# A change to a kernel

A Trainium2 kernel in raw Bass. Each change is traced through the code before it is run; then its result is given, and at the end why.

## The inputs

From the reference program:

~~~python
kernel_name = 'mk_seq_preln_d1_jaxref_r4_f90dc3'
~~~

The reference program's inputs, by name, type and shape:

~~~text
L0_attn_x: float32 [4, 1024, 256]
L0_attn_time_maa_k: float32 [1, 1, 256]
L0_attn_time_maa_v: float32 [1, 1, 256]
L0_attn_time_maa_r: float32 [1, 1, 256]
L0_attn_time_maa_g: float32 [1, 1, 256]
L0_attn_time_decay: float32 [16, 1]
L0_attn_time_faaaa: float32 [16, 1]
L0_attn_Wr: float32 [256, 256]
L0_attn_Wk: float32 [256, 256]
L0_attn_Wv: float32 [256, 256]
L0_attn_Wg: float32 [256, 256]
L0_attn_Wo: float32 [256, 256]
L0_attn_ln_w: float32 [256]
L0_attn_ln_b: float32 [256]
L0_ffn_gate_w: float32 [8, 256]
L0_ffn_w1: float32 [8, 256, 896]
L0_ffn_w2: float32 [8, 896, 256]
L0_ffn_w3: float32 [8, 256, 896]
~~~

## The kernel

This version passes the check below. Parts that the changes do not touch are left out, as marked.

~~~python
from contextlib import ExitStack
import numpy as np
import concourse.bass as bass
from concourse import mybir
F32 = mybir.dt.float32
F32R = mybir.dt.float32r
I32 = mybir.dt.int32
U32 = mybir.dt.uint32
ALU = mybir.AluOpType
ACT = mybir.ActivationFunctionType
AX_X = mybir.AxisListType.X
P = 128
B, T, C = 4, 1024, 256
NTOK = B * T
H = 16
N = C // H
KT = C // P
Q = P
TPS = 2
W = TPS * Q
STEPS = NTOK // W
SPB = T // W
HG = 4
NG = H // HG
GPS = TPS * NG
# ... lines 26 to 28 left out
E = 8
F = 896
FT = F // P
CAP = T * 2 // E * 5 // 4
SLOTS = B * CAP
# ... lines 34 to 39 stand in the diff
    alone = {}
    def __init__(self, const, reg=None, least=0):
        self.const, self.reg, self.least = const, reg, least
    def __sub__(self, k):
        return At(self.const - k, self.reg, self.least)
    def __add__(self, k):
        return At(self.const + k, self.reg, self.least)
    def count(self, per=1, more=0):
        v = per * self.const + more
        return v if self.reg is None else self.reg * per + v
    def wait(self, eng, sem, per=1, more=0):
        v = self.count(per, more)
        if self.reg is None:
            if v > 0:
                eng.wait_ge(sem, v)
        else:
            assert per * (self.least + self.const) + more > 0
            eng.wait_ge(sem, v)
            if eng in At.alone:
                eng.sem_inc(At.alone[eng], 1)
    def valid(self, n):
        return self.reg is not None or 0 <= self.const < n
class Chain:
    def __init__(self, eng, sem):
        self.eng, self.sem, self.n = eng, sem, 0
    def add(self, ins):
        self.n += 1
        ins.then_inc(self.sem, 1)
    def sync(self):
        self.eng.wait_ge(self.sem, self.n)
    def link(self, ins):
        self.add(ins)
        self.sync()
# ... lines 73 to 77 left out
def build(nc, x, maa, decay_row, decay_ch, u_row, wrT, wkT, wvT, wgT, woT, lnw, lnb, gateT, w1, w2, w3, out):
    disp = nc.dram_tensor("disp", [E * SLOTS, ROW], F32).ap()
    persist = ExitStack()
    with persist:
        def tensors(ctx):
            def sb(name, shape, dt=F32):
                return ctx.enter_context(nc.sbuf_tensor(name, shape, dt))
            def ps(name, shape):
                return ctx.enter_context(nc.psum_tensor(name, shape, F32))
            return sb, ps
        sems = {}
        def sem(name):
            if name not in sems:
                sems[name] = persist.enter_context(nc.semaphore(name))
            return sems[name]
        At.alone = {nc.sync: sem("sp_waited"), nc.gpsimd: sem("pool_waited")}
        sb, _ = tensors(persist)
        NW = KT * F
        whi = [[sb(f"whi0_{m}", [P, NW], F32R) for m in range(3)]]
        wlo = [[sb(f"wlo0_{m}", [P, NW], F32R) for m in range(3)]]
        wraw = [sb(f"wraw{k}", [P, NW]) for k in range(2)]
# ... lines 99 to 111 stand in the diff
    gate_sb = sb("gate_sb", [P, KT, E])
    maa_sb = sb("maa_sb", [P, 4, KT])
# ... lines 114 to 124 left out
    tri = sb("tri", [P, P])
    ones = sb("ones", [P, P])
# ... lines 127 to 134 left out
    iota_e = sb("iota_e", [P, E])
    base_i = sb("base_i", [P, E], I32)
    base = sb("base", [P, E])
    tok = sb("tok", [P, NTOK // P], I32)
# ... lines 139 to 168 left out
    row = [sb(f"row{k}", [P, TPS, ROW]) for k in range(2)]
# ... lines 170 to 172 left out
    lexp = sb("lexp", [P, TPS, E])
    lsum = sb("lsum", [P, TPS])
    lrec = sb("lrec", [P, TPS])
    top = sb("top", [P, TPS, 8])
    topi = sb("topi", [P, TPS, 8], U32)
    topf = sb("topf", [P, TPS, 2])
    hot = [[sb(f"hot{k}_{r}", [P, TPS, E]) for k in range(2)] for r in range(2)]
    took = [sb(f"took{r}", [P, TPS, E]) for r in range(2)]
    before = [sb(f"before{r}", [P, TPS, E]) for r in range(2)]
    over = sb("over", [P, TPS, E])
# ... lines 183 to 189 stand in the diff
    pK = ps("pK", [P, 512])
    pA = ps("pA", [P, KT, W])
    pB = ps("pB", [P, KT, W])
    pS = [ps(f"pS{k}", [P, HG, Q]) for k in range(2)]
# ... lines 194 to 198 left out
    p_count = pS[0][:, 0, 0:TPS * E].rearrange("p (t e) -> p t e", t=TPS)
# ... lines 200 to 203 left out
    set_dve, set_pool, set_act = sem("set_dve"), sem("set_pool"), sem("set_act")
    empty_out = sem("empty_out")
# ... lines 206 to 213 left out
    att_done, attm_ready, intra_done = sem("att_done"), sem("attm_ready"), sem("intra_done")
    ysq_ready, ssum_done, gstd_ready, yn_ready = sem("ysq_ready"), sem("ssum_done"), sem("gstd_ready"), sem("yn_ready")
    z_ready, zg_ready, wo_done = sem("z_ready"), sem("zg_ready"), sem("wo_done")
# ... lines 217 to 224 stand in the diff
    def walk(eng, step, before={}):
        for s in range(-1, SPB):
            if s in before:
                before[s]()
            step(At(s))
        with eng.Fori(SPB, STEPS - SPB + 1, SPB) as s0:
# ... lines 231 to 236 stand in the diff
        def _(sp):
            sp.dma_start(x_sb[:, 0:TPS, :], x_view[0][:, 0:TPS, :]).then_inc(x_in, 16)
            sp.dma_start(maa_sb[:], maa).then_inc(const_in, 16)
            for k in range(5):
                sp.dma_start(w_sb[k][:], weights[k].rearrange("(k p) c -> p k c", p=P)).then_inc(const_in, 16)
            for dst, src in ((gate_sb, gateT.rearrange("(k p) e -> p k e", p=P)), (lnw_sb, lnw), (lnb_sb, lnb), (u_sb, u_row)):
                sp.dma_start(dst[:], src).then_inc(const_in, 16)
            sp.wait_ge(x_in, 16)
            sp.dma_start(x_sb[:, TPS:T // P, :], x_view[0][:, TPS:, :]).then_inc(x_in, 16)
            for b in range(1, B):
                sp.wait_ge(x_in, 16 * (b + 1))
                sp.dma_start(x_sb[:, b * T // P:(b + 1) * T // P, :], x_view[b]).then_inc(x_in, 16)
            def clear_table():
                sp.wait_ge(set_pool, 3)
                for e in range(E):
                    sp.dma_start(disp[e * SLOTS:(e + 1) * SLOTS, :].rearrange("(p t) c -> p (t c)", p=P),
                                 empty[:, :, :].rearrange("p t c -> p (t c)")).then_inc(empty_out, 16)
            def step(s):
                front, post = s, s - 2
                if post.valid(STEPS):
                    post.wait(sp, x1_ready, 1, 1)
                    post.wait(sp, x1_out, 16)
                    q = post.count()
                    dst = out_view[q] if post.reg is None else out_view[bass.ds(q, 1)].rearrange("o p t c -> p (o t) c")
                    sp.dma_start(dst, x1[post.const % 2][:]).then_inc(x1_out, 16)
                if front.valid(STEPS):
                    front.wait(sp, rT_ready, 1, 1)
                    front.wait(sp, att_done, GPS)
                    if front.const == 0 and front.reg is None:
# ... lines 266 to 272 stand in the diff
            chain = Chain(pool, pool_chain)
            chain.add(nc.gpsimd.memset(ones[:], 1.0))
            chain.add(nc.gpsimd.memset(mhalf[:], -0.5))
            chain.add(nc.gpsimd.iota(lag_i[:], pattern=[[1, Q]], base=-1, channel_multiplier=-1))
            chain.add(nc.gpsimd.iota(col_i[:], pattern=[[1, Q]], base=0, channel_multiplier=0))
            chain.link(nc.gpsimd.iota(rest_i[:], pattern=[[0, 1]], base=Q - 1, channel_multiplier=-1))
            nc.gpsimd.affine_select(out=ident[:], in_=ones[:], compare_op=ALU.is_equal, fill=0.0,
                                    base=0, pattern=[[1, P]], channel_multiplier=-1).then_inc(set_pool, 1)
            def tables():
# ... lines 282 to 287 left out
                chain.add(nc.gpsimd.affine_select(out=tri[:], in_=ones[:], compare_op=ALU.is_ge, fill=0.0,
                                                  base=0, pattern=[[1, P]], channel_multiplier=-1))
                chain.sync()
                bd = blockdiag[:].rearrange("p (g n) -> p g n", n=N)
                chain.link(nc.gpsimd.affine_select(out=bd, in_=bd, compare_op=ALU.is_ge, fill=0.0,
                                                   base=0, pattern=[[-N, P // N], [0, N]], channel_multiplier=1))
                chain.link(nc.gpsimd.affine_select(out=bd, in_=bd, compare_op=ALU.is_ge, fill=0.0,
                                                   base=N - 1, pattern=[[N, P // N], [0, N]], channel_multiplier=-1))
                chain.reset()
                pool.wait_ge(set_act, 2)
                nc.gpsimd.affine_select(out=dmask[:], in_=dmask[:], compare_op=ALU.is_gt, fill=0.0,
                                        base=0, pattern=[[0, H], [1, Q]], channel_multiplier=-1).then_inc(set_pool, 1)
            def empty_rows():
                chain.link(nc.gpsimd.memset(empty[:], 0.0))
                chain.add(nc.gpsimd.tensor_copy(empty[:, :, ROW - 1].bitcast(I32), empty_i[:]))
# ... lines 303 to 314 stand in the diff
                    chain.link(nc.gpsimd.tensor_scalar(var1[:], mv1[:, :, 1], LN_EPS, None, ALU.add))
                    nc.gpsimd.tensor_tensor(rstd1[:], var1[:], mhalf[:, 0:TPS], ALU.pow).then_inc(rstd1_ready, 1)
                if front.valid(STEPS):
# ... lines 318 to 320 left out
                    pool.wait_ge(set_pool, 1)
# ... lines 322 to 325 left out
                if post.valid(STEPS):
                    post.wait(pool, stat2_ready, 1, 1)
                    pool.wait_ge(set_pool, 1)
                    chain.link(nc.gpsimd.tensor_scalar(var2[:], mv2[:, :, 1], LN_EPS, None, ALU.add))
                    nc.gpsimd.tensor_tensor(rstd2[:], var2[:], mhalf[:, 0:TPS], ALU.pow).then_inc(rstd2_ready, 1)
                if front.valid(STEPS):
                    front.wait(pool, intra_done, GPS)
                    front.wait(pool, rT_ready, 1, 1)
# ... lines 334 to 353 stand in the diff
                nc.scalar.dma_start(dst[:], src).then_inc(decay_in, 16)
            act.wait_ge(decay_in, 32)
# ... lines 356 to 363 left out
            nc.scalar.activation(sdecay[:], lam_ch[:], ACT.Exp, scale=float(Q)).then_inc(set_act, 1)
            def step(s):
                front, att, post, send = s, s - 1, s - 2, s - 3
                if front.valid(STEPS):
# ... lines 368 to 370 left out
                    nc.scalar.copy(xT[front.const % 2][:, :, 1:], pX[:]).then_inc(xT_ready, 1)
                if send.valid(STEPS):
                    send.wait(act, lsub_ready, 1, 1)
                    nc.scalar.activation(lexp[:], lsub[:], ACT.Exp).then_inc(lexp_ready, 1)
# ... lines 375 to 388 left out
                if front.valid(STEPS):
                    front.wait(act, proj_done[1], 1, 1)
                    front.wait(act, att_done, GPS)
                    nc.scalar.copy(kT[:], pB[:]).then_inc(kT_ready, 1)
                if post.valid(STEPS):
                    post.wait(act, x2t_done, 1, 1)
                    post.wait(act, logit_done)
                    nc.scalar.copy(x2T[:], pO_ch).then_inc(x2T_ready, 1)
                if front.valid(STEPS):
                    front.wait(act, proj_done[2], 1, 1)
                    front.wait(act, intra_done, GPS)
# ... lines 400 to 404 left out
                if att.valid(STEPS):
                    att.wait(act, yn_ready, 1, 1)
                    att.wait(act, zg_ready)
                    for k in range(KT):
# ... lines 409 to 415 stand in the diff
            dve.wait_ge(set_pool, 1)
            chain.link(nc.vector.tensor_copy(lag[:], lag_i[:]))
# ... lines 418 to 424 left out
            nc.vector.tensor_scalar(lam_row[:], lam_row[:], 1.0e30, -1.0, ALU.min, ALU.mult).then_inc(set_dve, 1)
# ... lines 426 to 429 left out
            def center_v():
# ... lines 431 to 435 left out
                nc.vector.tensor_tensor(wv4, wv4, vmean[:].unsqueeze(2).to_broadcast([P, KT * H, N]), ALU.subtract).then_inc(set_dve, 1)
                chain.reset()
            def bonus():
# ... lines 439 to 441 left out
                for h in range(H):
                    ins = nc.vector.scalar_tensor_tensor(dmask[:, h, :], ident[:], u_sb[:, h:h + 1], dmask[:, h, :],
# ... lines 444 to 451 left out
            def mixing(s, k):
                s.wait(dve, proj_done[k])
                for c in range(KT):
                    ins = nc.vector.scalar_tensor_tensor(mix[k][:, c, :], diff[:, c, :], maa_sb[:, k, c:c + 1],
                                                         xT[s.const % 2][:, c, 1:], ALU.mult, ALU.add)
                ins.then_inc(mix_ready[k], 1)
            def step(s):
                nxt, front, att, post, send = s + 1, s, s - 1, s - 2, s - 3
                par_f, par_p, par_s = front.const % 2, post.const % 2, send.const % 2
                def mask_scores(g):
                    att.wait(dve, att_done, GPS, g + 1)
                    att.wait(dve, intra_done, GPS, g - 3)
                    q = g % NG
                    nc.vector.tensor_tensor(attm[g % 4][:], pS[g % 2][:], dmask[:, q * HG:(q + 1) * HG, :],
                                            ALU.mult).then_inc(attm_ready, 1)
                def next_state(c):
# ... lines 468 to 474 left out
                    chain.link(nc.vector.tensor_tensor(kvm[:], p_kv[:, c], blockdiag[:].unsqueeze(1).to_broadcast([P, KT, P]), ALU.mult))
                    for k in range(KT):
# ... lines 477 to 488 stand in the diff
                        dve.wait_ge(x_in, 16 * (nxt_b + 2 if nxt.const else 1))
                        xa = x_sb[:, nxt.const * TPS:(nxt.const + 1) * TPS, :]
# ... lines 491 to 529 left out
                if o:
                    post.wait(dve, wo_done, 1, 1)
                    post.wait(dve, x1_out, 16, -16)
                    xs = post.count(TPS)
                    src = x_sb[:, xs:xs + TPS, :] if post.reg is None else x_sb[:, bass.ds(xs, TPS), :]
                    nc.vector.tensor_tensor(x1[par_p][:], src, pO_tok, ALU.add).then_inc(x1_ready, 1)
                    post.wait(dve, x1_ready, 1, 1)
# ... lines 537 to 540 left out
                if a:
                    for g in range(NG, GPS):
                        mask_scores(g)
                if f:
                    mixing(front, 1)
# ... lines 546 to 552 stand in the diff
                                                      rstd2[:, t:t + 1], ALU.subtract, ALU.mult)
# ... lines 554 to 589 stand in the diff
                    nc.vector.tensor_tensor(yn[:], pY[:], yn[:], ALU.mult).then_inc(yn_ready, 1)
                if f:
                    front.wait(dve, kt_done, 1, 1)
                    front.wait(dve, kv_done)
                    nc.vector.tensor_tensor(k_dec[:].rearrange("p t (h n) -> p t h n", n=N),
# ... lines 595 to 615 stand in the diff
        def _(pe):
            pe.wait_ge(set_pool, 1)
# ... lines 618 to 626 left out
            def group_norm(att, front):
# ... lines 628 to 631 left out
                for k in range(KT):
                    ins = nc.tensor.matmul(pX[:, k, :], blockdiag[:], ysq[:, k, :], start=True, stop=True)
# ... lines 634 to 641 stand in the diff
                    front.wait(pe, xT_ready)
                    for t in range(TPS):
                        for c in range(KT):
                            ins = nc.tensor.transpose(pX[:, c, t * Q:(t + 1) * Q], xn[:, t, c * P:(c + 1) * P], ident[:])
# ... lines 646 to 712 left out
                if post.valid(STEPS):
                    post.wait(pe, xn2_ready, 1, 1)
                    for t in range(TPS):
# ... lines 716 to 730 stand in the diff
                    for t in range(TPS):
                        for c in range(KT):
# ... lines 733 to 742 left out
                if post.valid(STEPS):
                    post.wait(pe, x2T_ready, 1, 1)
                    if att.valid(STEPS):
                        att.wait(pe, attm_ready, GPS, GPS)
# ... lines 747 to 752 left out
def phase_b(nc, sb, ps, ctx, sem, ident, whi, wlo, wraw, w1, w2, w3, disp, out):
    CW = max(n for _, n in CHUNKS) * P
    xtok = sb("xtok", [P, ST, ROW])
# ... lines 756 to 764 left out
    ysb = [sb(f"ysb{k}", [P, C]) for k in range(NY)]
    p1 = [ps(f"p1_{k}", [P, CW]) for k in range(2)]
# ... lines 767 to 773 stand in the diff
    weight_ready, index_ready = sem("weight_ready"), sem("index_ready")
    h_done, gated_ready, hid_ready = sem("h_done"), sem("gated_ready"), sem("hid_ready")
    hh_ready, hl_ready = sem("hh_ready"), sem("hl_ready")
    ffn_done, ysb_ready = sem("ffn_done"), sem("ysb_ready")
    added = [sem(f"added{k}") for k in range(NY)]
# ... lines 779 to 786 stand in the diff
    def pair(e):
        u = e.const % 2
        return e - u, u
    def walk(step):
        return step
# ... lines 792 to 799 left out
    def banks():
        for c, (t0, n) in enumerate(CHUNKS):
            if n * P * KT <= 512:
                yield c, range(KT), range(t0, t0 + n)
# ... lines 804 to 809 stand in the diff
    def bank_of(i, n):
        _, ks, ts = BANKS[i]
        w = len(ts) * P
        src = pt[n % 2][:, 0:len(ks) * w].rearrange("p (k s) -> p k s", k=len(ks))
        cut = (slice(None), slice(ks[0], ks[-1] + 1), slice(ts[0] * P, ts[0] * P + w))
        return src, cut
    def added_before(eng, e, more):
        even, u = pair(e)
        for r in range(NY):
            n = len(range(r, ST * u + more, NY))
            even.wait(eng, added[r], 16 * ST // NY, 16 * n)
    with nc.Block() as block:
        @block.sync
        def _(sp):
# ... lines 824 to 863 stand in the diff
                    if t == ST - 3 and (e + 1).valid(E):
                        keep_index(e + 1)
            run(pool, step)
# ... lines 867 to 880 stand in the diff
                e.wait(act, turned, TB, i + 1)
                nc.scalar.copy(xh[cut], src).then_inc(xh_ready, 1)
            def gate(e, c, f):
                k = (pair(e)[1] * HPE + c * FT + f) % 2
# ... lines 885 to 888 left out
            def hidden_hi(e, c, f):
# ... lines 890 to 895 left out
                nc.scalar.copy(hh[(u * NCH + c) % 2][:, f, 0:w], hid[k][:, 0:w]).then_inc(hh_ready, 1)
            def scale_out(e, t):
                j = ST * pair(e)[1] + t
                even, u = pair(e)
                e.wait(act, ffn_done, ST, t + 1)
                e.wait(act, weight_ready, 1, 1)
# ... lines 902 to 936 stand in the diff
                    for i in todo[:2]:
                        turn_hi(nxt, i)
# ... lines 939 to 942 left out
            def free_hidden(eng, e, c):
                n = c - 2 if c >= 2 else c - 2 + NCH
                past = e if c >= 2 else e - 1
                t0, cnt = CHUNKS[n]
                past.wait(eng, ffn_done, ST, t0 + cnt)
# ... lines 948 to 965 stand in the diff
                nc.vector.tensor_scalar(weight[e.const % 2][:], src, 1.0, None, ALU.mult).then_inc(weight_ready, 1)
                e.wait(dve, weight_ready, 1, 1)
                dve.sem_inc(rows_used, 1)
            def hidden_value(e, c, f):
# ... lines 970 to 973 left out
                nc.vector.tensor_tensor(hid[k][:, 0:w], gated[k][:, 0:w], p3[k][:, 0:w], ALU.mult).then_inc(hid_ready, 1)
            def hidden_lo(e, c, f):
# ... lines 976 to 980 left out
                nc.vector.tensor_tensor(hl[s][:, f, 0:w], hid[k][:, 0:w], hh[s][:, f, 0:w].bitcast(F32),
                                        ALU.subtract).then_inc(hl_ready, 1)
            def hidden(e, c):
                for f in range(FT):
                    hidden_value(e, c, f)
# ... lines 986 to 1004 stand in the diff
                    keep_weight(nxt)
            run(dve, step)
        @block.tensor
        def _(pe):
# ... lines 1009 to 1015 stand in the diff
                    for b, t in enumerate(ts):
                        ins = nc.tensor.transpose(src[:, a, b * P:(b + 1) * P], xtok[:, t, k * P:(k + 1) * P], ident[:])
                ins.then_inc(turned, 1)
            def up(e, c):
                u = pair(e)[1]
# ... lines 1021 to 1027 stand in the diff
                    e.wait(pe, hid_ready, HPE, c * FT + f - 1)
                    for m, dst in ((0, p1[k]), (1, p3[k])):
                        for kt in range(KT):
                            wcut = slice(kt * F + f * P, kt * F + (f + 1) * P)
# ... lines 1032 to 1036 left out
            def down(e, t):
                u = pair(e)[1]
                c = next(i for i, (t0, n) in enumerate(CHUNKS) if t0 <= t < t0 + n)
# ... lines 1040 to 1046 stand in the diff
                for f in range(FT):
                    a, b = hh[s][:, f, off:off + P], hl[s][:, f, off:off + P]
                    cut = slice(f * C, (f + 1) * C)
                    nc.tensor.matmul(py[j % 2][:, 0:C], a, hi[:, cut], start=(f == 0), stop=False)
# ... lines 1051 to 1059 left out
            def step(e):
                nxt = e + 1
# ... lines 1062 to 1082 left out
    att = "L0_attn_"
# ... lines 1084 to 1102 left out
~~~

## The check

Each version is built for the chip and then run in the instruction-level simulator with its race detector on. The run must end, and the outputs must be finite and agree with the reference within bounds. A version can fail by a data race, a semaphore race, a deadlock, NaN or inf, wrong values, a read of memory that it has not written, or a refusal by the build. The simulator fills memory that was never written with NaN and refuses most reads of bytes that still belong to an earlier tile. The race detector takes semaphore waits and drains, with what follows from them, as order. Queue order serves between TensorE's matmuls and transposes, except in the row-tile case below; on another engine it does not order a compute instruction's write after an earlier compute instruction's read, whatever the distance. It also counts as data races, when nothing orders them, two engines on one PSUM bank and 32-partition quadrant, reads included; two matmuls from different row tiles of one tiling mode into one bank and quadrant; and two Pool instructions in which different Q7 cores both read or both write the same 16 partitions, the cores being counted from each operand's start partition. A wait on an engine's compute instruction covers its earlier compute instructions. Most reads of SBUF or PSUM bytes last written under another tensor's name are refused, padding included.

## Change 1, to the kernel above

~~~diff
--- before.py
+++ after.py
@@ -34,6 +34,8 @@
 ST = SLOTS // P
 ROW = C + E + 1
 DROP = 1.0e6
+WP = 4
+WPC = KT * F // WP
 CHUNKS = [(0, 4), (4, 4), (8, 2)]
 NCH = len(CHUNKS)
 class At:
@@ -99,13 +101,17 @@
         ident = sb("ident", [P, P])
         with ExitStack() as ctx:
             phase_a(nc, *tensors(ctx), ctx, sem, ident, x, maa, decay_row, decay_ch, u_row,
-                    (wrT, wkT, wvT, wgT, woT), lnw, lnb, gateT, disp, out)
+                    (wrT, wkT, wvT, wgT, woT), lnw, lnb, gateT, disp, out, whi[0], wlo[0], wraw, (w1, w3))
         with ExitStack() as ctx:
             sb2, ps2 = tensors(ctx)
             whi.append([sb2(f"whi1_{m}", [P, NW], F32R) for m in range(3)])
             wlo.append([sb2(f"wlo1_{m}", [P, NW], F32R) for m in range(3)])
             phase_b(nc, sb2, ps2, ctx, sem, ident, whi, wlo, wraw, w1, w2, w3, disp, out)
-def phase_a(nc, sb, ps, ctx, sem, ident, x, maa, decay_row, decay_ch, u_row, weights, lnw, lnb, gateT, disp, out):
+def expert_views(w1, w3, w2):
+    return [w1.rearrange("e (k p) f -> e p k f", p=P), w3.rearrange("e (k p) f -> e p k f", p=P),
+            w2.rearrange("e (j p) c -> e p j c", p=P) if w2 is not None else None]
+def phase_a(nc, sb, ps, ctx, sem, ident, x, maa, decay_row, decay_ch, u_row, weights, lnw, lnb, gateT, disp, out,
+            whi, wlo, wraw, first_w):
     x_sb = sb("x_sb", [P, (STEPS + 1) * TPS, C])
     w_sb = [sb(f"w_sb{k}", [P, KT, C]) for k in range(5)]
     WR, WK, WV, WG, WO = w_sb
@@ -183,7 +189,7 @@
     slotf = sb("slotf", [P, TPS, E])
     pick = [sb(f"pick{k}", [P, TPS, E]) for k in range(2)]
     slot_k = sb("slot_k", [P, 2, TPS])
-    slot_i = sb("slot_i", [P, 2, TPS], I32)
+    slot_i = [sb(f"slot_i{k}", [P, 2, TPS], I32) for k in range(2)]
     mixt = sb("mixt", [P, KT, W])
     pX = ps("pX", [P, KT, W])
     pO = ps("pO", [P, 512])
@@ -217,8 +223,10 @@
     x1_ready, x1_out, stat2_ready, rstd2_ready = sem("x1_ready"), sem("x1_out"), sem("stat2_ready"), sem("rstd2_ready")
     xn2_ready, x2t_done, x2T_ready = sem("xn2_ready"), sem("x2t_done"), sem("x2T_ready")
     logit_done, lsub_ready, lexp_ready, took_ready = sem("logit_done"), sem("lsub_ready"), sem("lexp_ready"), sem("took_ready")
-    count_done, slot_ready, sent = sem("count_done"), sem("slot_ready"), sem("sent")
+    count_done, slot_ready, sent = sem("count_done"), sem("slot_ready"), [sem(f"sent{k}") for k in range(2)]
     dve_chain, pool_chain = sem("dve_chain"), sem("pool_chain")
+    w_in = [sem(f"w_in{k}") for k in range(2)]
+    whi_ready, wlo_ready = sem("whi_ready"), sem("wlo_ready")
     NCONST = 5 + 5
     x_view = x.rearrange("(b t p) c -> b p t c", b=B, p=P)
     out_view = out[0:NTOK, :].rearrange("(s t p) c -> s p t c", t=TPS, p=P)
@@ -231,6 +239,8 @@
             for j in range(SPB):
                 step(At(j, s0, SPB))
         for s in range(STEPS, STEPS + 3):
+            if s in before:
+                before[s]()
             step(At(s))
     with nc.Block() as block:
         @block.sync
@@ -266,7 +276,11 @@
                         sp.wait_ge(set_dve, 1)
                     for h in range(HPB):
                         sp.dma_start(r_heads[h * N:(h + 1) * N, :, h, :], rT[h * N:(h + 1) * N, :, :]).then_inc(heads_ready, 16)
-            walk(sp, step, {1: clear_table})
+            def first_weights():
+                for m in range(2):
+                    sp.dma_start(wraw[m][:].rearrange("p (k f) -> p k f", k=KT),
+                                 expert_views(*first_w, None)[m][0]).then_inc(w_in[m], 16)
+            walk(sp, step, {1: clear_table, STEPS: first_weights})
             sp.wait_ge(x1_out, 16 * STEPS)
         @block.gpsimd
         def _(pool):
@@ -303,12 +317,25 @@
                 chain.link(nc.gpsimd.memset(x_sb[:, STEPS * TPS:, :], 0.0))
                 chain.reset()
                 nc.gpsimd.engine_nop().then_inc(set_pool, 1)
+            def scatter(send):
+                send.wait(pool, slot_ready, 1, 1)
+                if send.reg is None and send.const == 0:
+                    pool.wait_ge(empty_out, 16 * E)
+                pool.wait_ge(set_pool, 1)
+                for k in range(2):
+                    for t in range(TPS):
+                        nc.gpsimd.indirect_dma_start(
+                            disp, bass.IndirectOffsetOnAxis(ap=slot_i[send.const % 2][:, k, t:t + 1], axis=0),
+                            row[send.const % 2][:, t, :], None,
+                            bounds_check=E * SLOTS - 1, oob_is_err=False).then_inc(sent[send.const % 2], 16)
             def step(s):
                 nxt, front, post, send = s + 1, s, s - 2, s - 3
                 if post.valid(STEPS):
                     post.wait(pool, wo_done)
                     post.wait(pool, z_ready, 1, 1)
                     nc.gpsimd.tensor_tensor(zg[:], z[:], gT[post.const % 2][:], ALU.mult).then_inc(zg_ready, 1)
+                if s.reg is None and s.const == STEPS + 1:
+                    scatter(send - 1)
                 if nxt.valid(STEPS):
                     nxt.wait(pool, stat1_ready, 1, 1)
                     pool.wait_ge(set_pool, 1)
@@ -334,20 +361,19 @@
                     nc.gpsimd.tensor_tensor(
                         r_dec[:].rearrange("p k (t i) -> p k t i", i=Q), rT[:].rearrange("p k (t i) -> p k t i", i=Q),
                         rdecay[:].unsqueeze(2).to_broadcast([P, KT, TPS, Q]), ALU.mult).then_inc(rdec_ready, 1)
-                if send.valid(STEPS):
-                    send.wait(pool, slot_ready, 1, 1)
-                    if send.reg is None and send.const == 0:
-                        pool.wait_ge(empty_out, 16 * E)
-                    pool.wait_ge(set_pool, 1)
-                    for k in range(2):
-                        for t in range(TPS):
-                            nc.gpsimd.indirect_dma_start(
-                                disp, bass.IndirectOffsetOnAxis(ap=slot_i[:, k, t:t + 1], axis=0),
-                                row[send.const % 2][:, t, :], None,
-                                bounds_check=E * SLOTS - 1, oob_is_err=False).then_inc(sent, 16)
+                if send.valid(STEPS) and s.const != STEPS:
+                    scatter(send)
+                if s.reg is None and s.const == STEPS:
+                    for m in range(2):
+                        for q in range(WP):
+                            cut = slice(q * WPC, (q + 1) * WPC)
+                            pool.wait_ge(whi_ready, WP * m + q + 1)
+                            nc.gpsimd.tensor_tensor(wlo[m][:, cut], wraw[m][:, cut], whi[m][:, cut].bitcast(F32),
+                                                    ALU.subtract).then_inc(wlo_ready, 1)
                 chain.reset()
             walk(pool, step, {0: tables, 1: empty_rows})
-            pool.wait_ge(sent, 16 * 2 * TPS * STEPS)
+            for k in range(2):
+                pool.wait_ge(sent[k], 16 * TPS * STEPS)
         @block.scalar
         def _(act):
             for dst, src in ((lam_row, decay_row), (lam_ch, decay_ch)):
@@ -409,7 +435,13 @@
                         ins = nc.scalar.activation(z[:, k, :], yn[:, k, :], ACT.Identity,
                                                    scale=lnw_sb[:, k:k + 1], bias=lnb_sb[:, k:k + 1])
                     ins.then_inc(z_ready, 1)
-            walk(act, step)
+            def first_high():
+                for m in range(2):
+                    act.wait_ge(w_in[m], 16)
+                    for q in range(WP):
+                        cut = slice(q * WPC, (q + 1) * WPC)
+                        nc.scalar.copy(whi[m][:, cut], wraw[m][:, cut]).then_inc(whi_ready, 1)
+            walk(act, step, {STEPS: first_high})
         @block.vector
         def _(dve):
             chain = Chain(dve, dve_chain)
@@ -477,12 +509,59 @@
                         ins = nc.vector.scalar_tensor_tensor(new[:, k, :], old[:, k, :], sdecay[:, k:k + 1], kvm[:, k, :],
                                                              ALU.mult, ALU.add)
                     ins.then_inc(state_ready, 1)
+                def route():
+                    send.wait(dve, lexp_ready, 1, 1)
+                    prob = row[par_s][:, :, C:C + E]
+                    chain.link(nc.vector.reduce_sum(lsum[:], lexp[:], axis=AX_X))
+                    chain.link(nc.vector.reciprocal(lrec[:], lsum[:]))
+                    ts = send.count(TPS)
+                    src = tok[:, ts:ts + TPS] if send.reg is None else tok[:, bass.ds(ts, TPS)]
+                    chain.add(nc.vector.tensor_copy(row[par_s][:, :, ROW - 1].bitcast(I32), src))
+                    chain.link(nc.vector.tensor_tensor(prob, lexp[:], lrec[:].unsqueeze(2).to_broadcast([P, TPS, E]), ALU.mult))
+                    for t in range(TPS):
+                        chain.add(nc.vector.max(top[:, t, :], prob[:, t, :]))
+                    chain.sync()
+                    for t in range(TPS):
+                        chain.add(nc.vector.max_index(topi[:, t, :], top[:, t, :], prob[:, t, :]))
+                    chain.sync()
+                    chain.link(nc.vector.tensor_copy(topf[:], topi[:, :, 0:2]))
+                    for k in range(2):
+                        chain.add(nc.vector.tensor_tensor(hot[par_s][k][:], iota_e[:].unsqueeze(1).to_broadcast([P, TPS, E]),
+                                                          topf[:, :, k:k + 1].to_broadcast([P, TPS, E]), ALU.is_equal))
+                    chain.sync()
+                    send.wait(dve, count_done)
+                    chain.link(nc.vector.tensor_tensor(took[par_s][:], hot[par_s][0][:], hot[par_s][1][:], ALU.add))
+                    nc.vector.tensor_tensor(before[par_s][:, 1, :], before[par_s][:, 0, :], took[par_s][:, 0, :],
+                                            ALU.add).then_inc(took_ready, 1)
+                    following = before[1 - par_s][:, 0, :]
+                    if send.const % SPB == SPB - 1:
+                        chain.add(nc.vector.memset(following, 0.0))
+                    else:
+                        send.wait(dve, took_ready, 1, 1)
+                        chain.add(nc.vector.tensor_tensor(following, before[par_s][:, 1, :], took[par_s][:, 1, :], ALU.add))
+                def slots():
+                    send.wait(dve, count_done, 1, 1)
+                    if send.const % SPB == 0 and not (send.reg is None and send.const == 0):
+                        chain.link(nc.vector.tensor_scalar(base[:], base[:], float(CAP), None, ALU.add))
+                    chain.add(nc.vector.tensor_scalar(over[:], p_count, float(CAP), DROP, ALU.is_gt, ALU.mult))
+                    chain.link(nc.vector.tensor_tensor(slotf[:], p_count, base[:].unsqueeze(1).to_broadcast([P, TPS, E]), ALU.add))
+                    chain.link(nc.vector.tensor_tensor(slotf[:], slotf[:], over[:], ALU.add))
+                    for k in range(2):
+                        chain.add(nc.vector.tensor_tensor(pick[k][:], slotf[:], hot[par_s][k][:], ALU.mult))
+                    chain.sync()
+                    for k in range(2):
+                        chain.add(nc.vector.reduce_sum(slot_k[:, k, :], pick[k][:], axis=AX_X))
+                    chain.sync()
+                    nc.vector.tensor_copy(slot_i[par_s][:], slot_k[:]).then_inc(slot_ready, 1)
                 a, f, o, r = att.valid(STEPS), front.valid(STEPS), post.valid(STEPS), send.valid(STEPS)
                 if r:
                     send.wait(dve, logit_done, 1, 1)
                     chain.link(nc.vector.reduce_max(lmax[:], p_logit, axis=AX_X))
                     nc.vector.tensor_tensor(lsub[:], p_logit, lmax[:].unsqueeze(2).to_broadcast([P, TPS, E]),
                                             ALU.subtract).then_inc(lsub_ready, 1)
+                    if not (a or f):
+                        route()
+                        slots()
                 if nxt.valid(STEPS):
                     if nxt.reg is None:
                         nxt_b = nxt.const // SPB
@@ -546,7 +625,7 @@
                 if o:
                     post.wait(dve, rstd2_ready, 1, 1)
                     post.wait(dve, stat2_ready, 1, 1)
-                    post.wait(dve, sent, 16 * 2 * TPS, -16 * 2 * TPS)
+                    post.wait(dve, sent[par_p], 16 * TPS, -16 * TPS * par_p)
                     post.wait(dve, x2t_done, 1, -1)
                     for t in range(TPS):
                         ins = nc.vector.tensor_scalar(row[par_p][:, t, 0:C], x1[par_p][:, t, :], mv2[:, t, 0:1],
@@ -554,36 +633,8 @@
                     ins.then_inc(xn2_ready, 1)
                 if f:
                     mixing(front, 2)
-                if r:
-                    send.wait(dve, lexp_ready, 1, 1)
-                    prob = row[par_s][:, :, C:C + E]
-                    chain.link(nc.vector.reduce_sum(lsum[:], lexp[:], axis=AX_X))
-                    chain.link(nc.vector.reciprocal(lrec[:], lsum[:]))
-                    ts = send.count(TPS)
-                    src = tok[:, ts:ts + TPS] if send.reg is None else tok[:, bass.ds(ts, TPS)]
-                    chain.add(nc.vector.tensor_copy(row[par_s][:, :, ROW - 1].bitcast(I32), src))
-                    chain.link(nc.vector.tensor_tensor(prob, lexp[:], lrec[:].unsqueeze(2).to_broadcast([P, TPS, E]), ALU.mult))
-                    for t in range(TPS):
-                        chain.add(nc.vector.max(top[:, t, :], prob[:, t, :]))
-                    chain.sync()
-                    for t in range(TPS):
-                        chain.add(nc.vector.max_index(topi[:, t, :], top[:, t, :], prob[:, t, :]))
-                    chain.sync()
-                    chain.link(nc.vector.tensor_copy(topf[:], topi[:, :, 0:2]))
-                    for k in range(2):
-                        chain.add(nc.vector.tensor_tensor(hot[par_s][k][:], iota_e[:].unsqueeze(1).to_broadcast([P, TPS, E]),
-                                                          topf[:, :, k:k + 1].to_broadcast([P, TPS, E]), ALU.is_equal))
-                    chain.sync()
-                    send.wait(dve, count_done)
-                    chain.link(nc.vector.tensor_tensor(took[par_s][:], hot[par_s][0][:], hot[par_s][1][:], ALU.add))
-                    nc.vector.tensor_tensor(before[par_s][:, 1, :], before[par_s][:, 0, :], took[par_s][:, 0, :],
-                                            ALU.add).then_inc(took_ready, 1)
-                    following = before[1 - par_s][:, 0, :]
-                    if send.const % SPB == SPB - 1:
-                        chain.add(nc.vector.memset(following, 0.0))
-                    else:
-                        send.wait(dve, took_ready, 1, 1)
-                        chain.add(nc.vector.tensor_tensor(following, before[par_s][:, 1, :], took[par_s][:, 1, :], ALU.add))
+                if r and (a or f):
+                    route()
                 if a:
                     att.wait(dve, gstd_ready, 1, 1)
                     chain.link(nc.vector.reciprocal(yn[:], yn[:]))
@@ -595,21 +646,8 @@
                                             pK_tok.rearrange("p t (h n) -> p t h n", n=N),
                                             kdecay[:].unsqueeze(1).unsqueeze(3).to_broadcast([P, TPS, H, N]),
                                             ALU.mult).then_inc(kdec_ready, 1)
-                if r:
-                    send.wait(dve, count_done, 1, 1)
-                    if send.const % SPB == 0 and not (send.reg is None and send.const == 0):
-                        chain.link(nc.vector.tensor_scalar(base[:], base[:], float(CAP), None, ALU.add))
-                    chain.add(nc.vector.tensor_scalar(over[:], p_count, float(CAP), DROP, ALU.is_gt, ALU.mult))
-                    chain.link(nc.vector.tensor_tensor(slotf[:], p_count, base[:].unsqueeze(1).to_broadcast([P, TPS, E]), ALU.add))
-                    chain.link(nc.vector.tensor_tensor(slotf[:], slotf[:], over[:], ALU.add))
-                    for k in range(2):
-                        chain.add(nc.vector.tensor_tensor(pick[k][:], slotf[:], hot[par_s][k][:], ALU.mult))
-                    chain.sync()
-                    for k in range(2):
-                        chain.add(nc.vector.reduce_sum(slot_k[:, k, :], pick[k][:], axis=AX_X))
-                    chain.sync()
-                    send.wait(dve, sent, 16 * 2 * TPS)
-                    nc.vector.tensor_copy(slot_i[:], slot_k[:]).then_inc(slot_ready, 1)
+                if r and (a or f):
+                    slots()
                 chain.reset()
             walk(dve, step, {0: center_v, 1: bonus, 2: lambda: dve.wait_ge(set_pool, 3)})
         @block.tensor
@@ -634,8 +672,20 @@
                 ins.then_inc(ssum_done, 1)
             def step(s):
                 front, att, post, send = s, s - 1, s - 2, s - 3
+                def count(send):
+                    if send.valid(STEPS):
+                        send.wait(pe, took_ready, 1, 1)
+                        if att.valid(STEPS):
+                            att.wait(pe, attm_ready, GPS, GPS)
+                        send.wait(pe, slot_ready)
+                        r = send.const % 2
+                        cnt = pS[0][:, 0, 0:TPS * E]
+                        nc.tensor.matmul(cnt, tri[:], took[r][:].rearrange("p t e -> p (t e)"), start=True, stop=False)
+                        nc.tensor.matmul(cnt, ones[:], before[r][:].rearrange("p t e -> p (t e)"), start=False, stop=True).then_inc(count_done, 1)
                 if s.reg is None and s.const == 1:
                     pe.wait_ge(set_pool, 2)
+                if not att.valid(STEPS):
+                    count(send)
                 if front.valid(STEPS):
                     front.wait(pe, xn_ready, 1, 1)
                     front.wait(pe, gstd_ready, 1, -1)
@@ -716,15 +766,8 @@
                         for c in range(KT):
                             ins = nc.tensor.transpose(pO_ch[:, c, t * Q:(t + 1) * Q], row[post.const % 2][:, t, c * P:(c + 1) * P], ident[:])
                     ins.then_inc(x2t_done, 1)
-                if send.valid(STEPS):
-                    send.wait(pe, took_ready, 1, 1)
-                    if att.valid(STEPS):
-                        att.wait(pe, attm_ready, GPS, GPS)
-                    send.wait(pe, slot_ready)
-                    r = send.const % 2
-                    cnt = pS[0][:, 0, 0:TPS * E]
-                    nc.tensor.matmul(cnt, tri[:], took[r][:].rearrange("p t e -> p (t e)"), start=True, stop=False)
-                    nc.tensor.matmul(cnt, ones[:], before[r][:].rearrange("p t e -> p (t e)"), start=False, stop=True).then_inc(count_done, 1)
+                if att.valid(STEPS):
+                    count(send)
                 if front.valid(STEPS):
                     front.wait(pe, mix_ready[2], 1, 1)
                     front.wait(pe, rT_ready, 1, 1)
@@ -767,7 +810,7 @@
     p3 = [ps(f"p3_{k}", [P, CW]) for k in range(2)]
     py = [ps(f"py{k}", [P, 512]) for k in range(2)]
     pt = [ps(f"pt{k}", [P, 512]) for k in range(2)]
-    rows_in, rows_used = sem("rows_in"), sem("rows_used")
+    rows_in, rows_used = [sem(f"rows_in{k}") for k in range(2)], sem("rows_used")
     w_in = [sem(f"w_in{k}") for k in range(2)]
     whi_ready, wlo_ready = sem("whi_ready"), sem("wlo_ready")
     turned, xh_ready, xl_ready = sem("turned"), sem("xh_ready"), sem("xl_ready")
@@ -779,8 +822,7 @@
     HPE = NCH * FT
     TB = 2 * NCH - 1
     rows_view = disp.rearrange("(e p t) c -> e p (t c)", e=E, p=P)
-    w_view = [w1.rearrange("e (k p) f -> e p k f", p=P), w3.rearrange("e (k p) f -> e p k f", p=P),
-              w2.rearrange("e (j p) c -> e p j c", p=P)]
+    w_view = expert_views(w1, w3, w2)
     def row_of(view, e):
         i = e.count()
         return view[i] if e.reg is None else view[bass.ds(i, 1)].squeeze(0)
@@ -804,6 +846,7 @@
             else:
                 for k in range(KT):
                     yield c, range(k, k + 1), range(t0, t0 + n)
+    ROW_LOADS = [(0, CHUNKS[0][1]), (CHUNKS[0][1], ST)]
     BANKS = list(banks())
     assert len(BANKS) == TB
     LAST_BANK = [max(i for i, b in enumerate(BANKS) if b[0] == c) for c in range(NCH)]
@@ -824,40 +867,55 @@
             def load_rows(e):
                 e.wait(sp, turned, TB)
                 e.wait(sp, rows_used, 2)
-                sp.dma_start(xtok[:].rearrange("p t c -> p (t c)"), row_of(rows_view, e)).then_inc(rows_in, 16)
+                for k, (a, b) in enumerate(ROW_LOADS):
+                    sp.dma_start(xtok[:, a:b, :].rearrange("p t c -> p (t c)"),
+                                 row_of(rows_view, e)[:, a * ROW:b * ROW]).then_inc(rows_in[k], 16)
             def load_weights(e, m):
                 even, u = pair(e)
                 k = (3 * u + m) % 2
-                e.wait(sp, whi_ready, 3, m - 1)
-                e.wait(sp, wlo_ready, 3, m - 1)
+                e.wait(sp, wlo_ready, 3 * WP, WP * (m - 1))
                 dst = wraw[k][:].rearrange("p (k f) -> p k f", k=KT if m < 2 else FT)
                 sp.dma_start(dst, row_of(w_view[m], e)).then_inc(w_in[k], 16)
             load_rows(At(0))
-            for m in range(3):
-                load_weights(At(0), m)
+            load_weights(At(0), 2)
             def step(e):
                 nxt = e + 1
                 if nxt.valid(E):
+                    for m in range(2):
+                        load_weights(nxt, m)
                     load_rows(nxt)
-                    for m in range(3):
-                        load_weights(nxt, m)
+                    load_weights(nxt, 2)
             run(sp, step)
         @block.gpsimd
         def _(pool):
             def keep_index(e):
-                e.wait(pool, rows_in, 16, 16)
-                pool.wait_ge(rows_in, 16)
+                for k in range(2):
+                    e.wait(pool, rows_in[k], 16, 16)
+                pool.wait_ge(rows_in[0], 16)
                 nc.gpsimd.tensor_copy(index[e.const % 2][:], xtok[:, :, ROW - 1].bitcast(I32)).then_inc(index_ready, 1)
                 e.wait(pool, index_ready, 1, 1)
                 pool.sem_inc(rows_used, 1)
+            def split_lo(e, m):
+                u = pair(e)[1]
+                k = (3 * u + m) % 2
+                for q in range(WP):
+                    cut = slice(q * WPC, (q + 1) * WPC)
+                    e.wait(pool, whi_ready, 3 * WP, WP * m + q + 1)
+                    pool.wait_ge(rows_in[0], 16)
+                    nc.gpsimd.tensor_tensor(wlo[e.const % 2][m][:, cut], wraw[k][:, cut], whi[e.const % 2][m][:, cut].bitcast(F32),
+                                            ALU.subtract).then_inc(wlo_ready, 1)
             keep_index(At(0))
+            split_lo(At(0), 2)
             def step(e):
+                if (e + 1).valid(E):
+                    for m in range(3):
+                        split_lo(e + 1, m)
                 added_before(pool, e, 0)
                 even, u = pair(e)
                 for t in range(ST):
                     j = ST * u + t
                     e.wait(pool, ysb_ready, ST, t + 1)
-                    pool.wait_ge(rows_in, 16)
+                    pool.wait_ge(rows_in[0], 16)
                     nc.gpsimd.indirect_dma_start(
                         out, bass.IndirectOffsetOnAxis(ap=index[e.const % 2][:, t:t + 1], axis=0),
                         ysb[j % NY][:], None, compute_op=ALU.add).then_inc(added[j % NY], 16)
@@ -867,14 +925,15 @@
             added_before(pool, At(E), 0)
         @block.scalar
         def _(act):
-            def split_hi(e, m):
+            def split_hi(e, m, q):
                 even, u = pair(e)
+                cut = slice(q * WPC, (q + 1) * WPC)
                 even.wait(act, w_in[(3 * u + m) % 2], 24, 16 * ((3 * u + m) // 2 + 1))
                 if m < 2:
                     e.wait(act, h_done, HPE, -HPE)
                 else:
                     e.wait(act, ffn_done, ST, -ST)
-                nc.scalar.copy(whi[e.const % 2][m][:], wraw[(3 * u + m) % 2][:]).then_inc(whi_ready, 1)
+                nc.scalar.copy(whi[e.const % 2][m][:, cut], wraw[(3 * u + m) % 2][:, cut]).then_inc(whi_ready, 1)
             def turn_hi(e, i):
                 u = e.const % 2
                 src, cut = bank_of(i, TB * u + i)
@@ -902,35 +961,32 @@
                 if e.reg is not None or ST * e.const + t >= NY:
                     even.wait(act, added[j % NY], 16 * ST // NY, 16 * (j // NY))
                 nc.scalar.activation(ysb[j % NY][:], py[j % 2][:, 0:C], ACT.Copy, scale=weight[e.const % 2][:, t:t + 1]).then_inc(ysb_ready, 1)
-            def hidden(e, c):
+            def hidden(e, c, pieces):
                 for f in range(FT):
                     gate(e, c, f)
                     if f:
                         hidden_hi(e, c, f - 1)
+                        if pieces:
+                            split_hi(e + 1, *pieces.pop(0))
                 hidden_hi(e, c, FT - 1)
             def scale_chunk(e, c):
                 t0, n = CHUNKS[c]
                 for t in range(t0, t0 + n):
                     scale_out(e, t)
-            for m in range(2):
-                split_hi(At(0), m)
             for i in range(TB):
                 turn_hi(At(0), i)
-            split_hi(At(0), 2)
+            for q in range(WP):
+                split_hi(At(0), 2, q)
             def step(e):
                 nxt = e + 1
                 more = nxt.valid(E)
-                hidden(e, 0)
-                if more:
-                    split_hi(nxt, 0)
-                hidden(e, 1)
+                pieces = [(m, q) for m in range(3) for q in range(WP)] if more else []
+                hidden(e, 0, pieces)
+                hidden(e, 1, pieces)
+                assert not pieces
                 scale_chunk(e, 0)
-                if more:
-                    split_hi(nxt, 1)
-                hidden(e, 2)
+                hidden(e, 2, pieces)
                 scale_chunk(e, 1)
-                if more:
-                    split_hi(nxt, 2)
                 t0, n = CHUNKS[2]
                 todo = list(range(TB)) if more else []
                 for t in range(t0, t0 + n):
@@ -948,18 +1004,13 @@
             run(act, step)
         @block.vector
         def _(dve):
-            def split_lo(e, m):
-                u = pair(e)[1]
-                k = (3 * u + m) % 2
-                e.wait(dve, whi_ready, 3, m + 1)
-                nc.vector.tensor_tensor(wlo[e.const % 2][m][:], wraw[k][:], whi[e.const % 2][m][:].bitcast(F32),
-                                        ALU.subtract).then_inc(wlo_ready, 1)
             def turn_lo(e, i):
                 src, cut = bank_of(i, TB * (e.const % 2) + i)
                 e.wait(dve, xh_ready, TB, i + 1)
                 nc.vector.tensor_tensor(xl[cut], src, xh[cut].bitcast(F32), ALU.subtract).then_inc(xl_ready, 1)
             def keep_weight(e):
-                e.wait(dve, rows_in, 16, 16)
+                for k in range(2):
+                    e.wait(dve, rows_in[k], 16, 16)
                 e.wait(dve, ysb_ready, ST, -ST)
                 col = e.count(1, C)
                 src = xtok[:, :, col] if e.reg is None else xtok[:, :, bass.ds(col, 1)].squeeze(2)
@@ -986,19 +1037,14 @@
                     if f:
                         hidden_lo(e, c, f - 1)
                 hidden_lo(e, c, FT - 1)
-            for m in range(2):
-                split_lo(At(0), m)
             for i in range(TB):
                 turn_lo(At(0), i)
             keep_weight(At(0))
-            split_lo(At(0), 2)
             def step(e):
                 nxt = e + 1
                 more = nxt.valid(E)
                 for c in range(NCH):
                     hidden(e, c)
-                    if more:
-                        split_lo(nxt, c)
                 if more:
                     for i in range(TB):
                         turn_lo(nxt, i)
@@ -1009,7 +1055,7 @@
             def turn(e, i):
                 n = TB * (e.const % 2) + i
                 _, ks, ts = BANKS[i]
-                e.wait(pe, rows_in, 16, 16)
+                e.wait(pe, rows_in[0 if ts[-1] < ROW_LOADS[0][1] else 1], 16, 16)
                 e.wait(pe, xl_ready, TB, i - 1)
                 src, _ = bank_of(i, n)
                 for a, k in enumerate(ks):
@@ -1021,7 +1067,7 @@
                 t0, n = CHUNKS[c]
                 w = n * P
                 e.wait(pe, xl_ready, TB, LAST_BANK[c] + 1)
-                e.wait(pe, wlo_ready, 3, 2)
+                e.wait(pe, wlo_ready, 3 * WP, 2 * WP)
                 hi, lo = whi[e.const % 2], wlo[e.const % 2]
                 for f in range(FT):
                     k = (u * HPE + c * FT + f) % 2
@@ -1040,7 +1086,7 @@
                 s = (u * NCH + c) % 2
                 j = ST * u + t
                 e.wait(pe, hl_ready, HPE, FT * (c + 1))
-                e.wait(pe, wlo_ready, 3, 3)
+                e.wait(pe, wlo_ready, 3 * WP, 3 * WP)
                 e.wait(pe, ysb_ready, ST, t - 1)
                 off = (t - CHUNKS[c][0]) * P
                 hi, lo = whi[e.const % 2][2], wlo[e.const % 2][2]
~~~

### Trace

1. Hunks, in order.
- `WP`, `WPC`: 4 pieces of 2*896/4 = 448 columns.
- `phase_a` also receives `whi[0], wlo[0], wraw, (w1, w3)`. `expert_views` is new.
- `slot_i` becomes two tensors, and `sent` two semaphores by parity.
- Phase A opens `w_in`, `whi_ready`, `wlo_ready`; phase B opens the same names.
- `walk` runs `before` hooks in the tail: SP loads expert 0's w1 and w3, ScalarE makes `whi`, Pool makes `wlo` at s=16.
- Pool: `scatter` is a function, and send 13 is delayed from s=16 to s=17.
- VectorE: `route`/`slots` move to the front of a step when neither `a` nor `f` holds. The waits on `sent` change.
- TensorE: `count(send)` moves to the front when `att` is invalid.
- Phase B: `rows_in` is split in two, `wlo` moves from VectorE to Pool, splits come in 4 pieces, and SP's load order changes.

2. Sizes: T=1024 and W=256 give SPB=4 and STEPS=16. `walk` runs -1..3, then s0=4, 8, 12, then 16, 17, 18. CAP=320, SLOTS=1280, ST=10, FT=7, NCH=3, HPE=21, TB=5. `slot_i` adds 16 payload bytes per partition, so the space sum can be skipped.

3. Does `post.wait(dve, sent[par_p], 16 * TPS, -16 * TPS * par_p)` ask for the right number? Each send adds 4*16=64. For post p the earlier sends of that parity number (p-par)/2, so 32*(p-par) is needed, which is 32p-32par. p=0 and p=1 give 0, so no wait. In the loop at j=1, const is -1 and the parity 1; the assertion sees 32*(4-1)-32=64. p=15 gives 448, which is sends 1,3,..,13. The end wait is 16*2*16=512, which is 8 sends. All agree.

4. The removed wait `send.wait(dve, sent, 16 * 2 * TPS)` guarded `slot_i`. Is the new write of `slot_i[par_s]` safe from send s-2's DMAs? VectorE waited for exactly those at post s, one step before send s, so the wait precedes the write. Increments on one `sent` cannot mix either: send s+2 needs `slot_ready`, which VectorE raises only after that wait. `slot_k`, read by the copy and rewritten next send, is ordered because `slots` begins with `count_done` s+1, and TensorE did `send.wait(pe, slot_ready)` before that count.

5. With that wait gone, successive sends may write `disp` together. Could they meet? Slots come from a running count plus `base`, so accepted rows differ, and rows over capacity receive DROP = 1e6 against a bound of 10239. Four DMAs of one send were already unordered among themselves under the same argument; the new pairs also hit distinct rows.

6. Pool's tail. s=16: zg(14), rstd2(14), then eight pieces waiting on `whi_ready` 1..8; scatter(13) is skipped. s=17: zg(15), `scatter(send - 1)` = send 13, rstd2(15), scatter(14). s=18: scatter(15). Can this lock? VectorE at s=16, post 14, needs `sent[0]` 448, evens through 12, and send 12 is issued at s=15. At s=17, post 15 needs send 13, which Pool issues after zg(15); zg needs `z_ready` 16 from ScalarE's s=16 and `wo_done` 15. Neither depends on VectorE's s=17 row write. ScalarE's `first_high` needs only SP's two loads, issued before SP's step 16. No cycle shows.

7. VectorE at s=17: a and f are false, so `lsub`, `route()`, `slots()` come first. `logit_done` 15 comes from TensorE's s=16 (post 14), and `lexp` is ScalarE's first live work at s=17. `route` raises `took_ready` 15; TensorE's first act at s=17 is `count(14)`, needing `took_ready` 15 and `slot_ready` 14, the latter from VectorE's s=16. `slots` then gets `count_done` 15. At s=18 the same happens for send 15. At s=-1 and 0 the send is invalid. Inside the loop `att.valid` is always true, so only the later call is built.

8. PSUM: `count(14)` writes pS[0] with no `attm_ready` wait. VectorE's mask reads of pS[0] at s=16 precede `took_ready` 15 on VectorE, and a wait on an instruction covers earlier ones. The previous `p_count` readers precede `slot_ready` 14. `following` is written after `send.wait(dve, count_done)`, which covers count(13)'s read of that buffer. `row[0]` receives prob for send 14 after the wait made at post 14.

9. New names in phase A: `wraw[m]` is written by SP, then read by ScalarE after `w_in[m]` 16 and by Pool after `whi_ready`. Pool reads `whi[m][:, cut].bitcast(F32)` and `wraw`, and writes `wlo`, all in SBUF, which the Trainium skill's GPSIMD page allows; only PSUM is barred. The operands start at partition 0, so each Q7 core keeps its own 16. `sem(name)` returns the same semaphore in both phases, so phase B begins with `w_in` 16 each and both ready counts at 8.

10. Phase B weight counts. Buffer k=(3u+m)%2. Buffer 0 takes e0m0, e0m2, e1m1 and buffer 1 takes e0m1, e1m0, e1m2: `24*even + 16*((3u+m)//2+1)` gives 16, 32, 48 on each. SP's `wlo_ready` 12e+4(m-1): e0m2 waits 4 (m0 finished), e1m0 waits 8 (e0m1), e1m1 waits 12 (e0m2), e1m2 waits 16 (e1m0). Each is the former occupant, and Pool's piece followed ScalarE's, so both readers are done. Only one load per semaphore is in flight.

11. Overwriting `whi`/`wlo` of expert e-1 with e+1: ScalarE waits `h_done` 21e or `ffn_done` 10e, and Pool's `wlo` write follows `whi_ready`. The earlier position of m=2 inside hidden(e,1) needs `ffn_done` 10e; ScalarE's scale_outs of e-1 already waited for those, so it is met on entry.

12. Pieces: f=1..6 pops six in chunk 0 and six in chunk 1, 12 in all, so the assertion holds. Does Pool, which does all of `split_lo(e+1)` before e's adds, starve ScalarE? `scale_chunk(e, 0)` comes after all 12 `whi` pieces, so Pool can finish and add. Piece m=2 needs SP to pass load_rows(e+1), which needs `turned` 5(e+1) and `rows_used` 2(e+1): keep_index(e) and keep_weight(e) ran in step e-1 or the prologue, as did e's turns. For e=0, Pool's prologue split needs `whi_ready` 12 from ScalarE's prologue, which waits only on turns and the m=2 load. For the last expert, e+1=8 is invalid everywhere.

13. Rows: loads cover tiles 0..3 and 4..9. Banks of chunk 0 end at t=3 and use `rows_in[0]`; the others use `rows_in[1]`. `keep_index` and `keep_weight`, which read all tiles, wait on both. Index reuse is covered by `added_before(pool, e, 0)`.

14. VectorE lost its `whi_ready` waits with `split_lo`. What else might have leaned on them? `turn_lo` waits `xh_ready`, and that follows `turned`, which covers earlier TensorE reads of xh and xl. TensorE's `up` and `down` name `xl_ready`, `hid_ready`, `hl_ready` and `ysb_ready` themselves. The waits in hidden_value and hidden_lo are partly left out; they recur per f, while the removed wait came once per chunk.

15. Weighing: no fault was met. The riskiest access is the write of `slot_i[par_s]` without its own wait, closed by `post.wait(dve, sent[par_p], 16 * TPS, -16 * TPS * par_p)`. Next is Pool's split ahead of the adds, closed by all pieces preceding `scale_chunk(e, 0)`. The forecast is that the version passes; unseen waits in phase B leave some doubt.

Verdict before the run: it passes the check (chance of passing: 88 in 100).

### Result

The version passed the check.

## Why change 1 passed

A near version failed with a semaphore race:

~~~text
SemaphoreRace: DVE (I-2248) waits for semaphore $156 sent >= 896, which can be met by Pool (I-643) (incremented it to 848), Pool (I-646) (incremented it to 864), Pool (I-649) (incremented it to 880), Pool (I-652) (incremented it to 896) and also by Pool (I-662) (incremented it to 912), Pool (I-665) (incremented it to 928), Pool (I-668) (incremented it to 944), Pool (I-671) (incremented it to 960): on hardware the wait may pass after either.
~~~

From that version to this one:

~~~diff
--- before.py
+++ after.py
@@ -224,5 +224,5 @@
     xn2_ready, x2t_done, x2T_ready = sem("xn2_ready"), sem("x2t_done"), sem("x2T_ready")
     logit_done, lsub_ready, lexp_ready, took_ready = sem("logit_done"), sem("lsub_ready"), sem("lexp_ready"), sem("took_ready")
-    count_done, slot_ready, sent = sem("count_done"), sem("slot_ready"), sem("sent")
+    count_done, slot_ready, sent = sem("count_done"), sem("slot_ready"), [sem(f"sent{k}") for k in range(2)]
     dve_chain, pool_chain = sem("dve_chain"), sem("pool_chain")
     w_in = [sem(f"w_in{k}") for k in range(2)]
@@ -328,5 +328,5 @@
                             disp, bass.IndirectOffsetOnAxis(ap=slot_i[send.const % 2][:, k, t:t + 1], axis=0),
                             row[send.const % 2][:, t, :], None,
-                            bounds_check=E * SLOTS - 1, oob_is_err=False).then_inc(sent, 16)
+                            bounds_check=E * SLOTS - 1, oob_is_err=False).then_inc(sent[send.const % 2], 16)
             def step(s):
                 nxt, front, post, send = s + 1, s, s - 2, s - 3
@@ -373,5 +373,6 @@
                 chain.reset()
             walk(pool, step, {0: tables, 1: empty_rows})
-            pool.wait_ge(sent, 16 * 2 * TPS * STEPS)
+            for k in range(2):
+                pool.wait_ge(sent[k], 16 * TPS * STEPS)
         @block.scalar
         def _(act):
@@ -552,6 +553,4 @@
                         chain.add(nc.vector.reduce_sum(slot_k[:, k, :], pick[k][:], axis=AX_X))
                     chain.sync()
-                    if send.reg is None:
-                        send.wait(dve, sent, 16 * 2 * TPS, -16 * 2 * TPS)
                     nc.vector.tensor_copy(slot_i[par_s][:], slot_k[:]).then_inc(slot_ready, 1)
                 a, f, o, r = att.valid(STEPS), front.valid(STEPS), post.valid(STEPS), send.valid(STEPS)
@@ -627,5 +626,5 @@
                     post.wait(dve, rstd2_ready, 1, 1)
                     post.wait(dve, stat2_ready, 1, 1)
-                    post.wait(dve, sent, 16 * 2 * TPS, -16 * 2 * TPS)
+                    post.wait(dve, sent[par_p], 16 * TPS, -16 * TPS * par_p)
                     post.wait(dve, x2t_done, 1, -1)
                     for t in range(TPS):
~~~

The weak place is VectorE's wait before it rewrites `row[par_p]`. In the tail Pool runs `scatter(send - 1)` (send 13) and `scatter(send)` (send 14) in step 17. VectorE calls `route()` and `slots()` for send 14 early in that step, so `slot_ready` can release send 14 before send 13 has landed.

The near version counted both on one `sent`. Its 896 is 64*15-64, sends 0 to 13, asked by post 15 in step 17 and again by send 15's `slots()` in step 18. The message does not say which is I-2248; the post wait is likely. Pool's 848 to 896 are then send 13's four DMAs and 912 to 960 send 14's. The message gives the rule: different increments can meet one wait. The DMA page of the Trainium skill agrees, asking for one semaphore per in-flight slot.

Here `.then_inc(sent[send.const % 2], 16)` puts send 14 on the other semaphore. Post 15 waits `sent[1]` for 32*15-32 = 448, the seven odd sends 1 to 13. The next increment there is send 15's, which needs a `slot_ready` raised after that wait. The same wait covers the `slot_i[par_s]` rewrite.

Before the change, `send.wait(dve, sent, 16 * 2 * TPS)` ahead of each `slot_ready` kept one send in flight.

The trace in hindsight. Step 4 decided it, with the counts of step 3. It stated that "Increments on one `sent` cannot mix" and rested that on `slot_ready`; such mixing is the near version's fault. Recounted: 32*15-32 = 448 = 7*64, and 8*64 = 512 at the end. Step 6 placed sends 13 and 14 together in step 17 but did not say that this is why two semaphores are used here.

Step 14 rested partly on left-out lines of `hidden_value` and `hidden_lo`, and step 5's distinct rows on a left-out start of `base`. The pass settles both for the simulator run, as it does the tail's freedom from deadlock; it settles nothing about the chip.

To carry over. When a change lets a second batch of DMAs start before the first is awaited, check whether both raise the semaphore that a partial-count wait reads. Unless the second batch's increments are ordered after that wait or after the increments it counts, different increments can meet that wait; giving each batch in flight its own semaphore, with the count redone per semaphore, cures it.
